# A change to a kernel

A Trainium2 kernel in raw Bass. Each change is traced through the code before it is run; then its result is given, and at the end why.

## The inputs

From the reference program:

~~~python
kernel_name = 'mk_conv_seq_d2_conv_nchw512_56f4fe'
~~~

The reference program's inputs, by name, type and shape:

~~~text
x: float32 [4, 512, 64, 64]
L0_conv_wq: float32 [512, 512]
L0_conv_wk: float32 [512, 512]
L0_conv_wv: float32 [512, 512]
L0_conv_dw_kernel: float32 [1536, 1, 5, 5]
L0_conv_pw_kernel: float32 [1536, 8, 1, 1]
L0_conv_proj_kernel: float32 [512, 1024, 1, 1]
L0_conv_bn_gamma: float32 [512]
L0_conv_bn_beta: float32 [512]
L0_conv_bn_mean: float32 [512]
L0_conv_bn_var: float32 [512]
L1_conv_w_branch: float32 [4, 128, 512]
L1_conv_b_branch: float32 [4, 128]
L1_conv_bn_gamma: float32 [4, 128]
L1_conv_bn_beta: float32 [4, 128]
L1_conv_w_att1: float32 [64, 512]
L1_conv_b_att1: float32 [64]
L1_conv_w_att2: float32 [512, 64]
L1_conv_b_att2: float32 [512]
L1_conv_w_fuse: float32 [512, 512]
L1_conv_b_fuse: float32 [512]
L1_conv_ln_gamma: float32 [512]
L1_conv_ln_beta: float32 [512]
~~~

## The kernel

This version passes the check below. Parts that the changes do not touch are left out, as marked.

~~~python
import itertools
from contextlib import ExitStack
import concourse.bass as bass
from concourse import mybir
F32 = mybir.dt.float32
F32R = mybir.dt.float32r
ALU = mybir.AluOpType
ACT = mybir.ActivationFunctionType
AX_X = mybir.AxisListType.X
P = 128
B, C, H, W = 4, 512, 64, 64
N = H * W
# ... lines 13 to 18 left out
NCH = N // CH
# ... lines 20 to 23 left out
PL = TS * TS
TG = (H + 2 * HALO) // TS
TN = TG * TG
# ... lines 27 to 41 left out
START = 2
VEC = ["bn0_gamma", "bn0_beta", "bn0_mean", "bn0_var", "b_branch", "bn1_gamma", "bn1_beta",
       "b_att2", "b_fuse", "ln_gamma", "ln_beta"]
def attention(nc, banks, io, dram):
    with ExitStack() as ctx:
# ... lines 47 to 50 left out
        XR, LR, TB, LATE, LT, OR = 2, 4, 4, 4, 2, 4
# ... lines 52 to 61 left out
        tiles = sb("tiles", [P, TB, 2, 3, TN])
# ... lines 63 to 68 left out
        loaded = sb("loaded", [P, LR, 3, TN])
# ... lines 70 to 88 left out
        out_hi = ctx.enter_context(nc.sbuf_tensor("out_hi", [P, OR, CH], F32R))
        ident = sb("ident", [P, P])
        mask = sb("mask", [P, SH])
        const_loaded = sem("att_const_loaded")
        zeroed = sem("zeroed")
        zero_rows = sem("zero_rows_written")
        cleared = sem("att_cleared")
        x_loaded = [sem(f"x_loaded{i}") for i in range(XR)]
        x_rounded = sem("x_rounded")
        x_split = [sem("x_split_v"), sem("x_split_p")]
        w_loaded = sem("w_loaded")
        w_rounded = sem("w_rounded")
        w_split = sem("w_split")
        taps_loaded = [sem(f"taps_loaded{i}") for i in range(2)]
        compacted = sem("compacted")
        w_proj_loaded = sem("w_proj_loaded")
        qkv_ready = sem("qkv_ready")
        evac = [sem(f"{n}_evacuated") for n in "qkv"]
        tile_written = [sem(f"tile_written{i}") for i in range(TB)]
        turned = sem("turned")
        key_t_ready = sem("key_t_ready")
        value_t_ready = sem("value_t_ready")
        chunk_scored = sem("chunk_scored")
        scores_ready = sem("scores_ready")
        key_sum_ready = sem("key_sum_ready")
        scores_masked = sem("scores_masked")
        score_turned = sem("score_turned")
        score_t_ready = sem("score_t_ready")
        w_mixed = sem("w_mixed")
        bn_loaded = sem("bn_rows_loaded")
        bn_shifted = sem("bn_rows_shifted")
        bn_rooted = sem("bn_rows_rooted")
        bn_inverted = sem("bn_rows_inverted")
        w_out_ready = sem("w_out_ready")
        w_out_written = sem("w_out_written")
        sums_placed = sem("key_sums_placed")
        summed = sem("den_summed")
        den_written = sem("inverse_written")
        inverse_loaded = [sem(f"inverse_loaded{i}") for i in range(OR)]
        inverse_seen = sem("inverse_seen")
        den_evac = sem("den_evac")
        inverted = sem("inverted")
        divided = sem("divided")
        out_rounded = sem("out_rounded")
        out_split = sem("out_split")
        w_part_rounded = sem("w_part_rounded")
        w_part_split = sem("w_part_split")
        out_written = [sem(f"out_written{i}") for i in range(OR)]
        tiles_loaded = [sem(f"tiles_loaded{i}") for i in range(LR)]
        columns_ready = sem("columns_ready")
        head_done = sem("head_done")
        toeplitz_ready = sem("toeplitz_ready")
        cready = [sem(f"conv_{n}_ready") for n in "qk"]
        cevac = [sem(f"conv_{n}_evacuated") for n in "qkv"]
# ... lines 143 to 148 stand in the diff
        W_BANKS = (banks[5], banks[7])
        def at(it, half, j):
            return 2 * NCH * it + NCH * half + j
        def pairs(eng, first, steady, final):
            first()
            with eng.Fori(1, IT - 1) as it:
                steady(it)
            final(IT - 1)
        def division(it, h, started):
            if 0 <= h < NCH - LATE:
                return (it - 1, 1, h + LATE) if started else None
            return (it, 0, h - (NCH - LATE)) if h < 2 * NCH - LATE else None
        def buffer(j):
            return j % 2 + 2 * (j // 4)
        def window(j, t):
            a, c = 1 - j // 4, 1 - j % 2
            return tiles[:, buffer(j), :, t, :].rearrange("p r (a c) -> p r a c", c=TG)[:, :, a:a + TO, c:c + TO]
        def chunk_of(bank):
            return bank[:, :].rearrange("p (r a c) -> p r a c", a=TO, c=TO)
        def plain_r(j):
            return TS * ((j // 2 + HALO) % TS) + HALO * (1 - j % 2)
        def rows(q, j):
            return q[:, :, 2 * TO * j:2 * TO * (j + 1)]
        with nc.Block() as block:
            @block.sync
            def _(sp):
                def load_x(it, j):
                    sp.dma_start(x_sb[:, j % XR, :, :],
                                 io["x_tiled"][it // HS].rearrange("(k p) n -> p k n", p=P)[:, :, j * CH:(j + 1) * CH]
                                 ).then_inc(x_loaded[j % XR], 16)
                def load_weights(it):
                    sp.dma_start(w_sb[:, :, :, :].rearrange("p k t m -> p (k t m)"), io["wT"][it % HS]).then_inc(w_loaded, 16)
                def load_taps(it, n):
                    sp.dma_start(taps[:, n % 2, :, :].rearrange("p g t -> p (g t)"),
                                 io["taps"][it % HS][:, n * 3 * LT * GT:(n + 1) * 3 * LT * GT]).then_inc(taps_loaded[n % 2], 16)
                def load_w_proj(it, half):
                    if not (isinstance(it, int) and it == 0 and half == 0):
# ... lines 186 to 196 stand in the diff
                                 ).then_inc(tiles_loaded[h % LR], 16)
                def write_q(it, h):
                    sp.wait_ge(cevac[T_Q], SH * it + h + 1)
                    sp.dma_start(dram["conv_q"][h], q_stage[:, h % 2, :]).then_inc(q_written[h % 2], 16)
                def spill(it, half, j):
                    sp.wait_ge(out_split, at(it, half, j) + 1)
                    for part, of in enumerate((out_hi, out_lo)):
                        sp.dma_start(dram["att"][it // HS][it % HS + HS * half][part][:, j * CH:(j + 1) * CH],
                                     of[:, j % OR, :].bitcast(F32)).then_inc(out_written[j % OR], 16)
                def write_inverse(it, half):
                    sp.wait_ge(inverted, 2 * it + half + 1)
                    sp.dma_start(dram["inverse"][half], den_sb[:, :]).then_inc(den_written, 16)
                def load_inverse(it, half, j):
                    if not (isinstance(it, int) and at(it, half, j) < OR):
                        sp.wait_ge(divided, START + at(it, half, j) - OR + 1)
                    sp.dma_start(inverse[:, j % OR, :],
                                 dram["inverse"][half][j * SH:(j + 1) * SH, None, :].to_broadcast([SH, HD, CH])
                                 ).then_inc(inverse_loaded[j % OR], 16)
                def write_w(it, half):
                    sp.wait_ge(w_part_split, 2 * it + half + 1)
                    for part, of in enumerate((w_part_hi, w_part_lo)):
                        sp.dma_start(dram["w_mix"][it // HS][it % HS + HS * half][part],
                                     of[:, :].bitcast(F32)).then_inc(w_out_written, 16)
                def plain(it, conv_of):
                    for j in range(NCH):
                        if conv_of is not None:
                            if j == 2:
                                write_inverse(conv_of, 1)
                            if j == 3:
                                sp.wait_ge(den_written, 16 * START + 32 * conv_of + 32)
                                for i in range(OR):
                                    load_inverse(conv_of, 1, i)
                            if j >= LATE:
                                load_inverse(conv_of, 1, j - LATE + OR)
                        if j + XR < NCH:
                            sp.wait_ge(qkv_ready, 3 * (NCH * it + j + 1))
                            load_x(it, j + XR)
                        write_tiles(it, j)
                        if conv_of is not None and j >= LATE:
                            spill(conv_of, 1, j - LATE)
                        if conv_of is not None:
                            if j == 4:
                                write_w(conv_of, 1)
# ... lines 240 to 246 stand in the diff
                    for h in range(SH):
                        write_q(it, h)
                        if h + LR < SH:
                            sp.wait_ge(columns_ready, SH * it + h + 1)
                            load_head(h + LR)
                        if h % 2 == 1 and (h < SH - 3 or not last):
                            n, groups = (h + 3) // 2, SH // LT
                            sp.wait_ge(toeplitz_ready, SH * it + LT * (n - 1))
                            load_taps(it + n // groups, n % groups)
                        if not last and h == 1:
                            load_weights(it + 1)
                        if not last and h in (3, 5):
                            load_x(it + 1, h // 2 - 1)
                        if h == 6:
                            write_w(it, 0)
                        if h == 8:
                            load_w_proj(it, 1)
                        if h == 1:
                            write_inverse(it, 0)
                        if h == 2:
                            sp.wait_ge(den_written, 16 * START + 32 * it + 16)
                            sp.sem_inc(inverse_seen, 1)
                            load_inverse(it, 0, 0)
                        if 2 <= h < NCH + 1:
                            load_inverse(it, 0, h - 1)
                        if division(it, h, started):
                            spill(*division(it, h, started))
                    for i in range(2):
                        sp.wait_ge(q_written[i], 16 * START + 16 * (SH // 2) * (it + 1))
                    sp.wait_ge(divided, START + at(it, 0, 0))
                    sp.wait_ge(zero_rows, 32 * B)
                    sp.dma_start(relu_c[:, :, :],
                                 dram["conv_q"].rearrange("j (o r) s -> (j o) r s", o=HD)).then_inc(conv_q_loaded, 16)
                def first():
                    for s in out_written + q_written + tile_written + [w_out_written, den_written]:
                        sp.sem_inc(s, 16 * START)
                    load_weights(0)
                    for j in range(XR):
                        load_x(0, j)
                    sp.dma_start(ident[:, :], io["ident"]).then_inc(const_loaded, 16)
                    sp.dma_start(mask[:, :], io["head_mask"]).then_inc(const_loaded, 16)
                    for n in range(2):
                        load_taps(0, n)
                    load_w_proj(0, 0)
                    sp.dma_start(out_sb[:, 0:2, :].rearrange("p v c -> p (v c)"), io["bn_rows"]).then_inc(bn_loaded, 16)
                    sp.wait_ge(zeroed, 1)
                    for b in range(B):
                        for row in (0, H2 - 1):
                            sp.dma_start(dram["x2"][b].rearrange("m p n -> p m n")[:, :, row * W2:(row + 1) * W2],
                                         relu_c[:, 0:KT, 0:W2]).then_inc(zero_rows, 16)
                    plain(0, None)
                    conv(0, False, False)
                    plain(1, 0)
                def steady(it):
                    conv(it, True, False)
                    plain(it + 1, it)
                def final(it):
                    conv(it, True, True)
                    write_inverse(it, 1)
                    write_w(it, 1)
                    sp.wait_ge(den_written, 16 * START + 32 * it + 32)
                    for i in range(OR):
                        load_inverse(it, 1, i)
                    for j in range(NCH):
                        if j + OR < NCH:
                            load_inverse(it, 1, j + OR)
                        spill(it, 1, j)
                    for s in out_written:
                        sp.wait_ge(s, 16 * START + 32 * at(IT, 0, 0) // OR)
                    sp.wait_ge(w_out_written, 16 * START + 64 * IT)
# ... lines 317 to 326 stand in the diff
                            nc.tensor.matmul(banks[t][:, :], wh, xh, start=(k == 0), stop=False)
                            nc.tensor.matmul(banks[t][:, :], wl, xh, start=False, stop=False)
                            last = nc.tensor.matmul(banks[t][:, :], wh, xl, start=False, stop=(k == KT - 1))
                        last.then_inc(qkv_ready, 1)
                def turn(it, j):
                    pe.wait_ge(compacted, NCH * it + j + 1)
                    pe.wait_ge(key_t_ready, NCH * it + j)
                    pe.wait_ge(value_t_ready, NCH * it + j)
                    for t, bank in ((T_K, KEY_BANK), (T_V, VALUE_BANK)):
                        for n in range(4):
                            last = nc.tensor.matmul(bank[:, n * P:(n + 1) * P], compact[:, t - T_K, n * P:(n + 1) * P], ident[:, :],
                                                    start=True, stop=True, is_transpose=True)
                    last.then_inc(turned, 1)
                def score(it, j):
                    pe.wait_ge(key_t_ready, NCH * it + j + 1)
                    pe.wait_ge(value_t_ready, NCH * it + j + 1)
                    for n in range(4):
                        last = nc.tensor.matmul(SCORE_BANK[:, 0:P + 1], key_t[:, j % 2, n, :], value_t[:, j % 2, n, :],
                                                start=(j == 0 and n == 0), stop=(j == NCH - 1 and n == 3))
                    last.then_inc(chunk_scored, 1)
                def turn_scores(it, half):
                    pe.wait_ge(scores_masked, 2 * it + half + 1)
                    nc.tensor.matmul(W_BANKS[half][:, 0:P], score_n[:, :], ident[:, :],
                                     start=True, stop=True, is_transpose=True).then_inc(score_turned, 1)
                def mix_weights(it, half):
                    pe.wait_ge(score_t_ready, 2 * it + half + 1)
                    pe.wait_ge(w_proj_loaded, 32 * it + 16 * half + 16)
                    nc.tensor.matmul(W_BANKS[half][:, :], score_t[:, :], w_proj[:, :],
                                     start=True, stop=True).then_inc(w_mixed, 1)
                def denominate(it, half):
                    pe.wait_ge(sums_placed, 2 * it + half + 1)
                    if half == 0:
                        pe.wait_ge(evac[T_Q], NCH * (it + 1))
                    else:
                        pe.wait_ge(conv_q_loaded, 16 * (it + 1))
                    pe.wait_ge(den_evac, START + 2 * it + half)
                    for j in range(NCH):
                        last = nc.tensor.matmul(DEN_BANK[:, :], score_d[:, P - SH * (j + 1):2 * P - SH * (j + 1)], rows((relu_q, relu_c)[half], j),
                                                start=(j == 0), stop=(j == NCH - 1))
# ... lines 366 to 373 stand in the diff
                            if j == 2:
                                mix_weights(conv_of, 1)
                            if j == 1:
                                denominate(conv_of, 1)
                        if j >= 2:
# ... lines 379 to 386 stand in the diff
                    w = toeplitz[:, h % 2, :, :].rearrange("p t (d m) -> p t d m", m=M)
                    q_bank, k_bank, v_bank = (of[h % 2] for of in CONV_BANKS)
                    x_q = loaded[:, h % LR, T_Q, :].rearrange("p (a c) -> p a c", c=TG)
                    pe.wait_ge(tiles_loaded[h % LR], 16 * (SH // LR) * it + 16 * (h // LR) + 16)
                    pe.wait_ge(toeplitz_ready, SH * it + h + 1)
                    if h >= 2:
                        pe.wait_ge(cevac[T_Q], SH * it + h - 1)
                    for d, (a, b) in enumerate(SHIFTS):
                        last = nc.tensor.matmul(q_bank[0:M, 0:TT], w[:, T_Q, d, :], x_q[:, a:a + TO, b:b + TO],
                                                start=(d == 0), stop=(d == len(SHIFTS) - 1))
                    last.then_inc(cready[T_Q], 1)
                    pe.wait_ge(columns_ready, SH * it + h + 1)
                    for t, bank in ((T_K, k_bank), (T_V, v_bank)):
                        if h >= 2:
                            pe.wait_ge(cevac[t], SH * it + h - 1)
                        for v in range(HV):
                            for d, (a, b) in enumerate(SHIFTS):
                                last = nc.tensor.matmul(bank[:, v * M:(v + 1) * M],
                                                        columns[:, h % 2, t - T_K, v + b, a * HT:(a + TO) * HT],
                                                        w[:, t, d, :], start=(d == 0), stop=(d == len(SHIFTS) - 1))
                        last.then_inc(cready[T_K] if t == T_K else head_done, 1)
                def conv(it):
                    for t in range(3):
                        pe.wait_ge(evac[t], NCH * (it + 1))
                    pe.wait_ge(key_t_ready, NCH * (it + 1))
                    pe.wait_ge(value_t_ready, NCH * (it + 1))
                    pe.wait_ge(w_out_ready, START + 2 * it)
                    for h in range(SH):
                        conv_head(it, h)
                        if h == 0:
                            turn_scores(it, 0)
                        if h == 1:
                            mix_weights(it, 0)
                    for t in range(3):
                        pe.wait_ge(cevac[t], SH * (it + 1))
                    pe.wait_ge(w_out_ready, START + 2 * it + 1)
                    for n in range(HV * PL):
                        last = nc.tensor.matmul(SCORE_BANK[:, 0:P + 1], ckey_t[:, n, :], cvalue_t[:, n, :],
                                                start=(n == 0), stop=(n == HV * PL - 1))
                    last.then_inc(scores_ready, 1)
                def first():
                    pe.wait_ge(const_loaded, 32)
                    plain(0, None)
                    conv(0)
                    plain(1, 0)
                def steady(it):
                    conv(it)
                    plain(it + 1, it)
                def final(it):
                    conv(it)
                    denominate(it, 1)
                    turn_scores(it, 1)
                    mix_weights(it, 1)
                pairs(pe, first, steady, final)
            @block.scalar
            def _(act):
                def copy(to, source):
                    return nc.scalar.activation(to, source, ACT.Copy)
                def round_x(it, j):
                    act.wait_ge(x_loaded[j % XR], 16 * (NCH // XR) * it + 16 * (j // XR + 1))
# ... lines 447 to 459 stand in the diff
                    act.wait_ge(chunk_scored, NCH * it + max(j - 1, 0))
                    copy(value_t[:, j % 2, :, 0:P], VALUE_BANK[:, :].rearrange("p (n m) -> p n m", m=P)).then_inc(value_t_ready, 1)
                def scores_to_mix(it, half):
                    act.wait_ge(score_turned, 2 * it + half + 1)
                    copy(score_t[:, :], W_BANKS[half][:, 0:P]).then_inc(score_t_ready, 1)
                def plain(it, conv_of):
                    if conv_of is not None:
                        act.wait_ge(divided, START + at(conv_of, 1, 0))
                    for j in range(NCH):
                        if j >= 2:
                            value_by_position(it, j - 2)
# ... lines 471 to 483 stand in the diff
                    copy(out_hi[:, j % OR, :], out_sb[:, j % OR, :]).then_inc(out_rounded, 1)
                def gather(it, h):
                    act.wait_ge(tiles_loaded[h % LR], 16 * (SH // LR) * it + 16 * (h // LR) + 16)
                    if h >= 2:
                        act.wait_ge(head_done, SH * it + h - 1)
                    for v in range(HV + 1):
                        last = copy(columns[:, h % 2, :, v, :].rearrange("p t (a v) -> p t a v", v=HT),
                                    loaded[:, h % LR, T_K:, :].rearrange("p t (a c) -> p t a c", c=TG)[:, :, :, v:v + TO - 1:HV])
                    last.then_inc(columns_ready, 1)
                def conv(it, started, last):
                    gather(it, 0)
                    for h in range(SH):
                        if h + 1 < SH:
                            gather(it, h + 1)
                        act.wait_ge(cready[T_Q], SH * it + h + 1)
                        act.wait_ge(q_written[h % 2], 16 * START + 16 * (SH // 2 * it + h // 2))
                        nc.scalar.activation(q_stage[:, h % 2, :], CONV_BANKS[T_Q][h % 2][0:M, 0:TT], ACT.Relu).then_inc(cevac[T_Q], 1)
                        if division(it, h, started):
                            round_out(*division(it, h, started))
                        if h == 1:
                            scores_to_mix(it, 0)
                        if not last and h == SH - 2:
                            round_x(it + 1, 0)
                        act.wait_ge(head_done, SH * it + h + 1)
                        to = cvalue_t[:, :, h * HD:(h + 1) * HD].rearrange("p (s r) o -> p s r o", s=HV)
                        copy(to, CONV_BANKS[T_V][h % 2][:, 0:HV * M].rearrange("p (s o r) -> p s r o", o=HD, r=PL)).then_inc(cevac[T_V], 1)
                def first():
                    round_x(0, 0)
                    act.wait_ge(bn_shifted, 1)
                    nc.scalar.activation(out_sb[:, 1, :], out_sb[:, 1, :], ACT.Sqrt).then_inc(bn_rooted, 1)
                    act.wait_ge(cleared, 3)
                    plain(0, None)
                    conv(0, False, False)
                    plain(1, 0)
                def steady(it):
                    conv(it, True, False)
                    plain(it + 1, it)
                def final(it):
                    conv(it, True, True)
                    scores_to_mix(it, 1)
                    for j in range(NCH):
                        round_out(it, 1, j)
                pairs(act, first, steady, final)
            @block.vector
            def _(dve):
                def keys_by_position(it, j):
                    dve.wait_ge(turned, NCH * it + j + 1)
                    dve.wait_ge(chunk_scored, NCH * it + max(j - 1, 0))
                    nc.vector.tensor_scalar(key_t[:, j % 2, :, :].rearrange("p n m -> p (n m)"), KEY_BANK[:, :],
                                            0.0, None, ALU.max).then_inc(key_t_ready, 1)
                def mask_scores(it, half):
                    if half:
                        dve.wait_ge(scores_ready, it + 1)
                    else:
                        dve.wait_ge(chunk_scored, NCH * (it + 1))
                    nc.vector.tensor_copy(key_sum[:, :], SCORE_BANK[:, P:P + 1]).then_inc(key_sum_ready, 1)
                    dve.wait_ge(key_sum_ready, 2 * it + half + 1)
                    dve.wait_ge(den_evac, START + 2 * it + half)
                    nc.vector.tensor_scalar(score_d[:, P - SH:P], mask[:, :], key_sum[:, 0:1], None,
                                            ALU.mult).then_inc(sums_placed, 1)
                    dve.wait_ge(score_turned, 2 * it + half)
                    nc.vector.tensor_tensor(score_n[:, :].rearrange("p (h d) -> p h d", d=HD),
                                            SCORE_BANK[:, 0:P].rearrange("p (h d) -> p h d", d=HD),
                                            mask[:, :, None].to_broadcast([P, SH, HD]), ALU.mult).then_inc(scores_masked, 1)
                def split_x(it, j):
                    dve.wait_ge(x_rounded, 2 * NCH * it + 2 * j + 2)
                    nc.vector.tensor_tensor(x_lo[:, j % XR, X_DVE, :], x_sb[:, j % XR, X_DVE, :],
                                            x_hi[:, j % XR, X_DVE, :].bitcast(F32), ALU.subtract).then_inc(x_split[0], 1)
                def split_weights(it):
                    dve.wait_ge(w_loaded, 16 * (it + 1))
                    nc.vector.tensor_copy(w_hi[:, :, :, :], w_sb[:, :, :, :]).then_inc(w_rounded, 1)
                    dve.wait_ge(w_rounded, it + 1)
# ... lines 556 to 563 stand in the diff
                    for t in (T_K, T_V):
                        dve.wait_ge(evac[t], NCH * it + j + 1)
                        last = nc.vector.tensor_copy(
                            compact[:, t - T_K, :].rearrange("p (r a c) -> p r a c", a=TO, c=TO), window(j, t))
                    last.then_inc(compacted, 1)
                def invert(it, half):
                    dve.wait_ge(summed, 2 * it + half + 1)
                    dve.wait_ge(w_out_written, 16 * START + 32 * (2 * it + half))
                    nc.vector.tensor_scalar(den_sb[:, :], DEN_BANK[:, :], EPS_ATT, None, ALU.add).then_inc(den_evac, 1)
                    dve.wait_ge(den_evac, START + 2 * it + half + 1)
                    nc.vector.reciprocal(den_sb[:, :], den_sb[:, :]).then_inc(inverted, 1)
                def divide(it, half, j):
                    used = NCH // OR * (2 * it + half) + j // OR
                    dve.wait_ge(inverse_loaded[j % OR], 16 * used + 16)
                    dve.wait_ge(out_written[j % OR], 16 * START + 32 * used)
                    factor = inverse[:, j % OR, :].rearrange("p (y x s) -> p y x s", y=TS, x=TS)
                    q = rows((relu_q, relu_c)[half], j).rearrange("p (y x) s -> p y x s", x=TS)
                    image = out_sb[:, j % OR, :].rearrange("p (a y c x) -> p a y x c", y=TS, x=TS, c=TO)
                    for n in range(2):
                        last = nc.vector.tensor_tensor(image[:, n], q[:, :, :, n * TO:(n + 1) * TO],
                                                       factor[:, :, :, n * TO:(n + 1) * TO], ALU.mult)
                    last.then_inc(divided, 1)
                def split_out(it, half, j):
                    dve.wait_ge(out_rounded, at(it, half, j) + 1)
                    nc.vector.tensor_tensor(out_lo[:, j % OR, :], out_sb[:, j % OR, :], out_hi[:, j % OR, :].bitcast(F32),
                                            ALU.subtract).then_inc(out_split, 1)
                def mixed_weights(it, half):
                    dve.wait_ge(bn_inverted, 2)
                    dve.wait_ge(w_mixed, 2 * it + half + 1)
                    nc.vector.tensor_tensor(w_proj[:, :], W_BANKS[half][:, :], scale_row[:, :], ALU.mult).then_inc(w_out_ready, 1)
                    dve.wait_ge(w_out_ready, START + 2 * it + half + 1)
                    dve.wait_ge(den_written, 16 * START + 16 * (2 * it + half + 1))
                    nc.vector.tensor_copy(w_part_hi[:, :], w_proj[:, :]).then_inc(w_part_rounded, 1)
                    dve.wait_ge(w_part_rounded, 2 * it + half + 1)
                    nc.vector.tensor_tensor(w_part_lo[:, :], w_proj[:, :], w_part_hi[:, :].bitcast(F32),
                                            ALU.subtract).then_inc(w_part_split, 1)
                def plain(it, conv_of):
                    for j in range(NCH):
                        if j == 4 and conv_of is not None:
                            mixed_weights(conv_of, 1)
                        if j >= 2:
                            keys_by_position(it, j - 2)
                        if conv_of is not None:
                            if j == 2:
                                invert(conv_of, 1)
                            if j >= LATE:
                                divide(conv_of, 1, j - LATE)
                        if j + 1 < NCH:
# ... lines 612 to 620 stand in the diff
                def conv(it, started, more):
                    for h in range(SH):
                        if division(it, h, started):
                            divide(*division(it, h, started))
                        dve.wait_ge(cready[T_K], SH * it + h + 1)
                        to = ckey_t[:, :, h * HD:(h + 1) * HD].rearrange("p (s r) o -> p s r o", s=HV)
                        nc.vector.tensor_scalar(
                            to, CONV_BANKS[T_K][h % 2][:, 0:HV * M].rearrange("p (s o r) -> p s r o", o=HD, r=PL), 0.0, None,
                            ALU.max).then_inc(cevac[T_K], 1)
                        if division(it, h, started):
                            split_out(*division(it, h, started))
                        if h == 3:
                            mixed_weights(it, 0)
                        if more and h == SH - 3:
                            split_weights(it + 1)
                    if more:
                        split_x(it + 1, 0)
                    mask_scores(it, 1)
                def first():
                    for s in (divided, w_out_ready, den_evac):
                        dve.sem_inc(s, START)
                    nc.vector.memset(score_d[:, :], 0.0)
                    nc.vector.memset(relu_c[:, 0:KT, 0:W2], 0.0).then_inc(zeroed, 1)
                    split_weights(0)
                    split_x(0, 0)
                    dve.wait_ge(bn_loaded, 16)
                    nc.vector.tensor_scalar(out_sb[:, 1, :], out_sb[:, 1, :], EPS_BN, None, ALU.add).then_inc(bn_shifted, 1)
                    dve.wait_ge(bn_rooted, 1)
                    nc.vector.reciprocal(scale_row[:, :], out_sb[:, 1, :]).then_inc(bn_inverted, 1)
                    dve.wait_ge(bn_inverted, 1)
                    nc.vector.tensor_tensor(scale_row[:, :], scale_row[:, :], out_sb[:, 0, :], ALU.mult).then_inc(bn_inverted, 1)
                    nc.vector.memset(value_t[:, :, :, P:P + 1], 1.0)
                    nc.vector.memset(cvalue_t[:, :, P:P + 1], 1.0).then_inc(cleared, 1)
                    dve.wait_ge(cleared, 3)
                    dve.wait_ge(const_loaded, 32)
                    plain(0, None)
                    conv(0, False, True)
                    plain(1, 0)
                def steady(it):
                    conv(it, True, True)
                    plain(it + 1, it)
                def final(it):
                    conv(it, True, False)
                    invert(it, 1)
                    mixed_weights(it, 1)
                    for j in range(NCH):
                        divide(it, 1, j)
                        split_out(it, 1, j)
                pairs(dve, first, steady, final)
            @block.gpsimd
            def _(pool):
                def split_x(it, j):
                    pool.wait_ge(x_rounded, 2 * NCH * it + 2 * j + 1)
                    nc.gpsimd.tensor_tensor(x_lo[:, j % XR, X_POOL, :], x_sb[:, j % XR, X_POOL, :],
                                            x_hi[:, j % XR, X_POOL, :].bitcast(F32), ALU.subtract).then_inc(x_split[1], 1)
# ... lines 676 to 700 left out
                def first():
                    split_x(0, 0)
                    for n in range(2):
                        nc.gpsimd.memset(tiles[:, 2 * n:2 * n + 2, :, :, :].rearrange("p b r t s -> p (b r t s)"), 0.0).then_inc(cleared, 1)
# ... lines 705 to 713 left out
def edges(nc, banks, io, dram, out):
    with ExitStack() as ctx:
# ... lines 716 to 742 left out
        att_hi, att_lo = (ctx.enter_context(nc.sbuf_tensor(f"att_{n}", [P, 2, HALF, CH], F32R)) for n in ("hi", "lo"))
# ... lines 744 to 747 left out
        w_proj_hi, w_proj_lo = (ctx.enter_context(nc.sbuf_tensor(f"w_proj_{n}", [P, TILES, C], F32R)) for n in ("hi", "lo"))
# ... lines 749 to 824 left out
        with nc.Block() as block:
            @block.sync
            def _(sp):
                def load_mixed(p, i):
                    for part, to in enumerate((w_proj_hi, w_proj_lo)):
                        sp.dma_start(to[:, i * HALF:(i + 1) * HALF, :].bitcast(F32),
                                     dram["w_mix"][p].rearrange("t u p o -> p u t o")[:, part, i * HALF:(i + 1) * HALF, :]
                                     ).then_inc(w_proj_loaded[i], 16)
                def load_att(p, j, i):
                    n = bass.ds(j * CH, CH)
                    for part, to in enumerate((att_hi, att_lo)):
                        sp.dma_start(to[:, i, :, :].bitcast(F32),
                                     dram["att"][p].rearrange("t u p n -> p u t n")[:, part, i * HALF:(i + 1) * HALF, n]
# ... lines 838 to 855 left out
                def load_rows(b, j, k, written=None):
                    used = START + chunk(b, j)
                    rows = dram["x2"][b][k][:, bass.ds(j * PIX, XR * W2)]
# ... lines 859 to 869 left out
                def write_x2(p, j, slot):
                    sp.wait_ge(summed, KT * chunk(p, j) + 2 * KT)
                    sp.dma_start(dram["x2"][p].rearrange("m p n -> p m n")[:, :, bass.ds(j * PIX + W2, PIX)],
# ... lines 873 to 915 left out
                def load_out(b, j):
                    sp.dma_start(x_out[:, j % 2, :, :],
                                 dram["x2"][b].rearrange("m p n -> p m n")[:, :, j * PIX + W2:(j + 1) * PIX + W2]
# ... lines 919 to 1119 left out
            def _(dve):
# ... lines 1121 to 1158 left out
                def sums(n, s, part):
                    if part == 0:
# ... lines 1161 to 1216 left out
                def drain(p, b):
                    if b is not None:
                        for part in range(2):
                            sums(KT * chunk(b, NCH), (KT - 1) % 2, part)
# ... lines 1221 to 1275 left out
def program(nc, io, out):
    dram = {
        "tiles": nc.dram_tensor("tiles_dram", [P, PL, 3 * TN], F32, kind="Internal").ap(),
        "w_mix": nc.dram_tensor("w_mix_dram", [B, TILES, 2, P, C], F32, kind="Internal").ap(),
        "inverse": nc.dram_tensor("inverse_dram", [2, P, CH], F32, kind="Internal").ap(),
        "conv_q": nc.dram_tensor("conv_q_dram", [SH, M, TT], F32, kind="Internal").ap(),
        "att": nc.dram_tensor("att_dram", [B, TILES, 2, P, N], F32, kind="Internal").ap(),
        "x2": nc.dram_tensor("x2_dram", [B, KT, P, H2 * W2], F32, kind="Internal").ap(),
    }
    with ExitStack() as ctx:
        banks = [ctx.enter_context(nc.psum_tensor(f"bank{i}", [P, CH], F32)) for i in range(8)]
        attention(nc, banks, io, dram)
        edges(nc, banks, io, dram, out)
# ... lines 1289 to 1335 left out
~~~

## The check

Each version is built for the chip and then run in the instruction-level simulator with its race detector on. The run must end, and the outputs must be finite and agree with the reference within bounds. A version can fail by a data race, a semaphore race, a deadlock, NaN or inf, wrong values, a read of memory that it has not written, or a refusal by the build. The simulator fills memory that was never written with NaN and refuses most reads of bytes that still belong to an earlier tile. The race detector takes semaphore waits and drains, with what follows from them, as order. Queue order serves between TensorE's matmuls and transposes, except in the row-tile case below; on another engine it does not order a compute instruction's write after an earlier compute instruction's read, whatever the distance. It also counts as data races, when nothing orders them, two engines on one PSUM bank and 32-partition quadrant, reads included; two matmuls from different row tiles of one tiling mode into one bank and quadrant; and two Pool instructions in which different Q7 cores both read or both write the same 16 partitions, the cores being counted from each operand's start partition. A wait on an engine's compute instruction covers its earlier compute instructions. Most reads of SBUF or PSUM bytes last written under another tensor's name are refused, padding included.

## Change 1, to the kernel above

~~~diff
--- before.py
+++ after.py
@@ -143,6 +143,10 @@
         q_written = [sem(f"q_written{i}") for i in range(2)]
         conv_q_loaded = sem("conv_q_loaded")
         T_Q, T_K, T_V = range(3)
+        def tile_writes(n):
+            return 3 if n == buffer(NCH - 1) else 2
+        def place(j, t):
+            return ((1, 2, 3) if j < NCH - 1 else (3, 1, 2))[t]
         X_DVE, X_POOL = slice(0, KT - 1), slice(KT - 1, KT)
         KEY_BANK, VALUE_BANK, SCORE_BANK, DEN_BANK = banks[3], banks[4], banks[5], banks[6]
         CONV_BANKS = ((banks[0], banks[3]), (banks[1], banks[4]), (banks[2], banks[7]))
@@ -186,11 +190,14 @@
                         sp.wait_ge(w_out_written, 16 * START + 32 * (2 * it + half))
                     sp.dma_start(w_proj[:, :], io["projT"][it % HS + HS * half]).then_inc(w_proj_loaded, 16)
                 def write_tiles(it, j):
-                    for t in range(3):
-                        sp.wait_ge(evac[t], NCH * it + j + 1)
-                    sp.dma_start(dram["tiles"][:, 2 * j:2 * j + 2, :],
-                                 tiles[:, buffer(j), :, :, :].rearrange("p r t s -> p r (t s)")
-                                 ).then_inc(tile_written[buffer(j)], 16)
+                    parts = ((T_Q, T_K, T_V),) if j < NCH - 1 else ((T_K, T_V), (T_Q,))
+                    for part in parts:
+                        for t in part:
+                            sp.wait_ge(evac[t], NCH * it + j + 1)
+                        lo, hi = part[0], part[-1] + 1
+                        sp.dma_start(dram["tiles"][:, 2 * j:2 * j + 2, lo * TN:hi * TN],
+                                     tiles[:, buffer(j), :, lo:hi, :].rearrange("p r t s -> p r (t s)")
+                                     ).then_inc(tile_written[buffer(j)], 16)
                 def load_head(h):
                     sp.dma_start(loaded[:, h % LR, :, :].rearrange("p t s -> p (t s)"),
                                  dram["tiles"][h * HD:(h + 1) * HD].rearrange("i r n -> (i r) n")
@@ -240,7 +247,7 @@
                             if j == 6:
                                 load_w_proj(it, 0)
                     for n in range(TB):
-                        sp.wait_ge(tile_written[n], 16 * START + 32 * (it + 1))
+                        sp.wait_ge(tile_written[n], 16 * START + 16 * tile_writes(n) * (it + 1))
                     for h in range(LR):
                         load_head(h)
                 def conv(it, started, last):
@@ -317,10 +324,10 @@
                 pairs(sp, first, steady, final)
             @block.tensor
             def _(pe):
-                def qkv(it, j):
+                def qkv(it, j, of):
                     for part in x_split:
                         pe.wait_ge(part, NCH * it + j + 1)
-                    for t in range(3):
+                    for t in of:
                         pe.wait_ge(evac[t], NCH * it + j)
                         for k in range(KT):
                             wh, wl, xh, xl = w_hi[:, k, t, :], w_lo[:, k, t, :], x_hi[:, j % XR, k, :], x_lo[:, j % XR, k, :]
@@ -366,8 +373,8 @@
                     last.then_inc(summed, 1)
                 def plain(it, conv_of):
                     pe.wait_ge(w_split, it + 1)
-                    for j in range(NCH):
-                        qkv(it, j)
+                    for j in range(NCH - 1):
+                        qkv(it, j, (T_Q, T_K, T_V))
                         if conv_of is not None:
                             if j == 1:
                                 turn_scores(conv_of, 1)
@@ -379,8 +386,12 @@
                             score(it, j - 2)
                         if j >= 1:
                             turn(it, j - 1)
+                    qkv(it, NCH - 1, (T_K, T_V))
+                    score(it, NCH - 3)
+                    turn(it, NCH - 2)
+                    qkv(it, NCH - 1, (T_Q,))
+                    turn(it, NCH - 1)
                     score(it, NCH - 2)
-                    turn(it, NCH - 1)
                     score(it, NCH - 1)
                     denominate(it, 0)
                 def conv_head(it, h):
@@ -447,13 +458,13 @@
                     for tiles_of in (X_POOL, X_DVE):
                         copy(x_hi[:, j % XR, tiles_of, :], x_sb[:, j % XR, tiles_of, :]).then_inc(x_rounded, 1)
                 def query(it, j):
-                    act.wait_ge(qkv_ready, 3 * NCH * it + 3 * j + T_Q + 1)
+                    act.wait_ge(qkv_ready, 3 * NCH * it + 3 * j + place(j, T_Q))
                     r = plain_r(j)
                     nc.scalar.activation(relu_q[:, r:r + 2, :].rearrange("p r s -> p (r s)"), banks[T_Q][:, :], ACT.Relu)
-                    act.wait_ge(tile_written[buffer(j)], 16 * START + 32 * it + 16 * (j // 2 % 2))
+                    act.wait_ge(tile_written[buffer(j)], 16 * START + 16 * tile_writes(buffer(j)) * it + 16 * (j // 2 % 2))
                     copy(window(j, T_Q), chunk_of(banks[T_Q])).then_inc(evac[T_Q], 1)
                 def key(it, j):
-                    act.wait_ge(qkv_ready, 3 * NCH * it + 3 * j + T_K + 1)
+                    act.wait_ge(qkv_ready, 3 * NCH * it + 3 * j + place(j, T_K))
                     copy(window(j, T_K), chunk_of(banks[T_K])).then_inc(evac[T_K], 1)
                 def value_by_position(it, j):
                     act.wait_ge(turned, NCH * it + j + 1)
@@ -471,13 +482,14 @@
                         if conv_of is not None:
                             if j == 2:
                                 scores_to_mix(conv_of, 1)
-                        query(it, j)
                         if j + 1 < NCH:
+                            query(it, j)
                             round_x(it, j + 1)
                         if conv_of is not None and j >= LATE:
                             round_out(conv_of, 1, j - LATE)
                         key(it, j)
                     value_by_position(it, NCH - 2)
+                    query(it, NCH - 1)
                     value_by_position(it, NCH - 1)
                 def round_out(it, half, j):
                     act.wait_ge(divided, START + at(it, half, j) + 1)
@@ -556,8 +568,8 @@
                     nc.vector.tensor_tensor(w_lo[:, :, :, :], w_sb[:, :, :, :], w_hi[:, :, :, :].bitcast(F32),
                                             ALU.subtract).then_inc(w_split, 1)
                 def value(it, j):
-                    dve.wait_ge(qkv_ready, 3 * NCH * it + 3 * j + T_V + 1)
-                    dve.wait_ge(tile_written[buffer(j)], 16 * START + 32 * it + 16 * (j // 2 % 2))
+                    dve.wait_ge(qkv_ready, 3 * NCH * it + 3 * j + place(j, T_V))
+                    dve.wait_ge(tile_written[buffer(j)], 16 * START + 16 * tile_writes(buffer(j)) * it + 16 * (j // 2 % 2))
                     nc.vector.tensor_copy(window(j, T_V), chunk_of(banks[T_V])).then_inc(evac[T_V], 1)
                 def compress(it, j):
                     dve.wait_ge(turned, NCH * it + j)
@@ -612,9 +624,10 @@
                             split_x(it, j + 1)
                         value(it, j)
                         compress(it, j)
+                        if j == NCH - 1:
+                            keys_by_position(it, NCH - 2)
                         if conv_of is not None and j >= LATE:
                             split_out(conv_of, 1, j - LATE)
-                    keys_by_position(it, NCH - 2)
                     keys_by_position(it, NCH - 1)
                     mask_scores(it, 0)
                     invert(it, 0)
~~~

### Trace

1. The hunks, in order.
   - Helpers: `tile_writes(n)` is 3 for `buffer(NCH - 1)`, else 2; `place(j, t)` gives the rank of a bank's `qkv_ready` increment.
   - `write_tiles`: for the last j the DMA is split into a K,V part and a Q part, both on `tile_written[buffer(j)]`.
   - The SP wait that closes `plain` uses `16 * tile_writes(n) * (it + 1)`.
   - PE `qkv` takes the list `of`, touching `banks[0..2]`, `evac` and `qkv_ready`.
   - PE `plain`: the last chunk runs K,V, then `score`, `turn`, then Q; `turn(7)` now precedes `score(6)`.
   - ACT `query` and `key` use `place`; `query` has a new `tile_written` threshold.
   - ACT `plain`: for j = 7 `query` moves behind `key(7)` and `value_by_position(6)`.
   - DVE `value`: new thresholds. DVE `plain`: `keys_by_position(6)` moves in front of the last `split_out`.

2. Constants. H = W = 64 gives N = 4096, and CH = 512 fits `[P, CH]` F32 banks of one 2 KiB bank, so NCH = 8. `buffer(j) = j % 2 + 2 * (j // 4)` gives 0,1,0,1,2,3,2,3 for j = 0..7. So `buffer(7)` is 3, shared with j = 5 only. Slot 3 gets one write at j = 5 and two at j = 7, that is 48 per `it`; slots 0 to 2 get 32.

3. Are the thresholds right? For slot 3, j = 5: `j // 2 % 2` = 0, threshold 32 + 48·it, which is all earlier writes. For j = 7: `j // 2 % 2` = 1, threshold 48 + 48·it, which is the write of j = 5. The closing wait is 32 + 48·(it + 1). The counts agree for it = 0, 1 and later.

4. Can the wait of `query(7)` be met by the wrong DMA? The K,V part of j = 7 may already be counting when `query(7)` waits for 48 + 48·it. That DMA is issued after `sp.wait_ge(evac[t], NCH * it + j + 1)` for T_V, and `value(7)` raises `evac[T_V]` only after its own wait for the same value on `tile_written[3]`. So the write of j = 5 has filled the count before the K,V part adds to it. The two parts of j = 7 share a semaphore, but the next wait asks for both. This suspicion closes.

5. Shapes of the split DMAs. `tiles` is `[P, TB, 2, 3, TN]`. The K,V part is `tiles[:, 3, :, 1:3, :]`, viewed as p × 2 × 2TN, into `dram["tiles"][:, 14:16, TN:3 * TN]`. The Q part is p × 2 × TN into `0:TN`. Sizes match and together they cover the old region. The K,V DMA reads t = 1, 2 while `query(7)` writes t = 0, so those two are disjoint.

6. `qkv_ready` order. For j < 7 PE raises it in order Q, K, V: `place` 1, 2, 3. For j = 7 K gives 22, V 23, Q 24 (it = 0); `place` returns 1, 2 and 3 for K, V and Q. This is consistent.

7. Deadlock at the tail of `plain`?
   - PE runs qkv(7; K,V), score(5), turn(6), qkv(7; Q), turn(7), score(6), score(7).
   - turn(6) needs `compacted` 7 and `key_t_ready`, `value_t_ready` 6. DVE runs keys(5) and ACT value_by_position(5) at the head of trip 7, so these come.
   - turn(7) needs `compacted` 8 and both ready counts at 7. keys(6) and value_by_position(6) need `turned` 7 and `chunk_scored` 5, which is score(4), issued in trip 6. They do not need score(6).
   - compress(7) needs `turned` 7 and `evac` K, V at 8, both available before qkv Q.
   - keys(7) and value_by_position(7) need `turned` 8 and `chunk_scored` 6, which is score(5).
   - SP stalls in `write_tiles(7)` for `evac[T_Q]` before `spill(conv_of, 1, 3)`; `query(7)` needs only PE and the write of j = 5, already issued. No cycle appears.

8. Banks. turn(7) overwrites `banks[3]` and `banks[4]` after both ready counts reach 7, so their earlier readers are done. `compact` is read by turn(7) after `compacted` 8, and compress(7) waited for `turned` 7. `banks[0]` is next written in `conv`, after `pe.wait_ge(evac[t], NCH * (it + 1))`. `denominate(it, 0)` waits for `evac[T_Q]` at 8(it + 1), which covers the `relu_q` write of `query(7)`. PSUM is in order.

9. Who protects the K part of the tiles slot? `key` is
   `act.wait_ge(qkv_ready, 3 * NCH * it + 3 * j + place(j, T_K))` then `copy(window(j, T_K), chunk_of(banks[T_K])).then_inc(evac[T_K], 1)`.
   It has no wait on `tile_written`. In the earlier code `query(it, j)` stood ahead of it on ACT in each trip and made that wait, which covered `key` as well. For j = 0 to 6 this still holds.

10. For j = 7 the ACT order is now value_by_position(5), `round_out` when there is a `conv_of`, `key(7)`, value_by_position(6), `query(7)`. So `key(7)` writes before the wait for 48 + 48·it. Its target is `tiles[:, 3, :, T_K, ...]` with a = 1 - 7 // 4 = 0, c = 1 - 7 % 2 = 0. For j = 5 the window is also a = 0, c = 0. The DMA of j = 5 reads `tiles[:, 3, :, 0:3, :]`, the K plane with that window included. It is a write after a DMA read of the same bytes.

11. Does another chain order the two? ACT's last `tile_written[3]` wait is in `query(5)`, with 32 + 48·it, before that DMA was issued.
   - `key(7)` waits for `qkv_ready` 22: PE behind it waits for `x_split` 8 and `evac[T_K]` 7, neither of which follows from the DMA's completion.
   - value_by_position(5) waits for `turned` and `chunk_scored`; their sources are compress(5) and earlier scores.
   - `round_out(conv_of, 1, 3)` waits for `divided`, and DVE's `divide` of trip 7 stands ahead of `value(7)`, the DVE instruction that does wait for the write of j = 5.
   - `round_x(7)` waits for `x_loaded[1]`; that load is issued in SP trip 5 ahead of `write_tiles(5)`, and SP never waits for `tile_written` inside the loop.
   - The Trainium skill (DMA: Bandwidth & Descriptors) says completion is not FIFO per issuing engine, and the order an author has is the completion semaphore.
   No order remains. `value(7)` carries its own wait, so only the K plane is exposed.

12. Remaining place: `keys_by_position(6)` ahead of `split_out` on DVE keeps its `turned` and `chunk_scored` waits, and `split_out` only starts later. Nothing is lost there.

13. Weighing. Counts, shapes, bank order and progress hold. The one fault is the wait that `key(7)` inherited from `query(7)` and lost when `query(7)` moved behind it. It is present on every schedule as a missing order, already in `plain(0, None)`. The forecast is a data race in SBUF: ACT's write of the K plane of tiles slot 3 against the DMA store of chunk 5.

Verdict before the run: it fails with a data race (chance of passing: 5 in 100).

### Result

The version failed with a data race.

~~~text
RaceCondition: Single-core race (core 0)
WRITE(tiles) without proper synchronization with prior op READ(tiles) that updates tile_written3 to 48, but this WRITE only waited on tile_written3 >= 32. The prior op is SDMA packets on HWDGE queue of SP (qSPDynamicHW) engines 0,1,2,3,4,5,6,7,8,9,10,11,12,13,14,15 (#28 on engine 0).
Prior Instruction I-117 :  SP DMACopy wait:S[v_evacuated]>=6 out=[dt.float32@tiles_dram_set+8670:[[13872, 128], [1, 1734]]] in=[dt.float32@tiles_set+5202:[[6936, 128], [1, 1734]]] queue=qSPDynamicHW mode=Copy oob_is_err=True cce_op=AluOpType.bypass single_packet=False ant_dge_precooked=True  update:S[tile_written3]+=16
Current Instruction I-4186 : ACT Activation wait:S[qkv_ready]>=22 out=[dt.float32@tiles_set+5491:[[6936, 128], [867, 2], [17, 16], [1, 16]]] in=[dt.float32@bank1_set:[[512, 128], [1, 512]], 0, 1, 0] func=ActivationFunctionType.Copy  update:S[k_evacuated]++1
~~~

## Trying a fix

Steps 9 to 11 found it: I-4186 is `key(7)` writing the K window of tiles slot 3, having waited only for `tile_written3` at 32, while I-117, chunk 5's store, raises it to 48. `key` must make that wait itself; `query` and `value` already do.

~~~diff
--- before.py
+++ after.py
@@ -466,4 +466,5 @@
                 def key(it, j):
                     act.wait_ge(qkv_ready, 3 * NCH * it + 3 * j + place(j, T_K))
+                    act.wait_ge(tile_written[buffer(j)], 16 * START + 16 * tile_writes(buffer(j)) * it + 16 * (j // 2 % 2))
                     copy(window(j, T_K), chunk_of(banks[T_K])).then_inc(evac[T_K], 1)
                 def value_by_position(it, j):
~~~

`key(7)` now waits for 48 + 48·it, so chunk 5's store has finished reading. SP issues that store in its trip 5 without needing `key(7)`, so no deadlock follows. The K,V store of chunk 7 needs `evac[T_K]` from `key(7)`, so its increments come after the new wait; for earlier chunks the wait repeats `query`'s. The remaining risk is a second fault hidden in the reordered tail. Chance of passing: 90 in 100.

The patched version passed the check.

The run confirms that `key` waiting for the slot's earlier stores removes the race, and it shows no second fault; the patched version was not run on a chip. The patch cures the fault. For `key(7)` it gives up only the overlap with chunk 5's store, which was the race itself; for j = 0 to 6 the wait repeats `query`'s. The split store and the late `query(7)` stay.

## Why change 1 failed

The deciding rule is in the Trainium skill, DMA: Bandwidth & Descriptors: the completion semaphore at its full count is the order an author has. Before the change `query(it, j)` made that wait in front of `key` on ACT. A chip lacks this order too, so the store may send new K values in place of chunk 5's. How often it would do so was not measured.

The trace in hindsight. The forecast before the first run was right. Steps 9 to 11 decided it, and they hold. The patched version differs from the failing one only by the wait in `key`, so its pass in the simulator bears out what steps 4, 7 and 12 concluded: the shared semaphore of the split store, progress at the tail of `plain`, and the moved `keys_by_position`. No second fault was named.

To carry over. When an instruction moves later on its queue, list the semaphore waits it carried, and check for each instruction it now follows whether that one relied on those waits, above all before a write to a slot that a DMA still reads.
